# A change to a kernel

A Trainium2 kernel in raw Bass. Each change is traced through the code before it is run; then its result is given, and at the end why.

## The inputs

From the reference program:

~~~python
kernel_name = 'mk_gnn_resnorm_d2_gnn_r8_48f0ff'
~~~

The reference program's inputs, by name, type and shape:

~~~text
x: float32 [6250, 128]
src: int32 [206250]
dst: int32 [206250]
edge_attr_64: float32 [206250, 64]
L0_gnn_W_pre: float32 [320, 128]
L0_gnn_b_pre: float32 [128]
L0_gnn_W_post1: float32 [1664, 128]
L0_gnn_b_post1: float32 [128]
L0_gnn_W_post2: float32 [128, 128]
L0_gnn_b_post2: float32 [128]
L1_gnn_gcn_w: float32 [128, 128]
L1_gnn_gcn_b: float32 [128]
L1_gnn_gat_w: float32 [128, 256]
L1_gnn_att_src: float32 [2, 128]
L1_gnn_att_dst: float32 [2, 128]
L1_gnn_gat_b: float32 [128]
L1_gnn_ln_gamma: float32 [128]
L1_gnn_ln_beta: float32 [128]
~~~

## The kernel

This version passes the check below. Parts that the changes do not touch are left out, as marked.

~~~python
from contextlib import ExitStack
import concourse.bass as bass
from concourse import mybir
F32 = mybir.dt.float32
BF16 = mybir.dt.bfloat16
F16 = mybir.dt.float16
I32 = mybir.dt.int32
ALU = mybir.AluOpType
ACT = mybir.ActivationFunctionType
ds = bass.ds
N = 6250
E = 206250
NP = 6400
NB = NP // 128
# ... lines 15 to 19 left out
W = 32
# ... lines 21 to 28 left out
WD = 6
DW = 30
DB = WD * DW
# ... lines 32 to 39 left out
KW = 64 + W
GROUPS = [(g * 512, min(512, NP - g * 512)) for g in range((NP + 511) // 512)]
# ... lines 42 to 76 left out
def build(nc, d, out, upto=99):
    with ExitStack() as top:
        def sem(name):
            return top.enter_context(nc.semaphore(name))
        def sbt(stack, name, shape, dt=F32):
            return stack.enter_context(nc.sbuf_tensor(name, shape, dt))
        def pst(stack, name, shape, dt=F32):
            return stack.enter_context(nc.psum_tensor(name, shape, dt))
# ... lines 85 to 102 left out
        acc = sbt(top, "acc", [128, 5, NP])
# ... lines 104 to 115 left out
        with ExitStack() as ph:
            xT = acc[:, 0, :]
# ... lines 118 to 139 left out
            pw = [pst(ph, f"pw{k}", [128, 512]) for k in range(4)]
            pb = [pst(ph, f"pb{k}", [128, 512]) for k in range(2)]
# ... lines 142 to 180 left out
            def _(e):
# ... lines 182 to 198 left out
                e.memset(acc[:, 1:5, :], 0.0).then_inc(p_z, 1)
# ... lines 200 to 263 left out
            def _(e):
                ch = Chain(e, p_d)
                R = lambda k: rows[0:1, k, 0:NCH]
# ... lines 267 to 275 left out
                Q = lambda k: rows[0:1, k, 0:NPR]
# ... lines 277 to 363 left out
                for b in range(0, NB, 10):
                    e.wait_ge(p_mm, b + 10)
                    ch(e.memset(acc[:, 0, b * 128:(b + 10) * 128], 0.0))
# ... lines 367 to 409 left out
def phase_l0(nc, d, v):
    sbt, pst = v["sbt"], v["pst"]
# ... lines 412 to 415 left out
    acc, baseF, tb = v["acc"], v["baseF"], v["tb"]
    ident, iotaW, nid, onesb = v["ident"], v["iotaW"], v["nid"], v["onesb"]
    Atab, Btab, MM, MD, DF = v["Atab"], v["Btab"], v["MM"], v["MD"], v["DF"]
    with ExitStack() as ph:
        ms = sbt(ph, "ms", [128, 4, 4], I32)
        md = sbt(ph, "md", [128, 4, 8], I32)
        ZR = sbt(ph, "ZR", [128, 4, CH])
        WB = sbt(ph, "WB", [128, 4, 128])
# ... lines 424 to 426 left out
        EE = sbt(ph, "EE", [128, 4, 2, CH])
        oh = sbt(ph, "oh", [128, 4, 8, W])
        ohb = sbt(ph, "ohb", [128, 4, 4, W], BF16)
        ST = sbt(ph, "ST", [128, 2, 2, CH])
        BS = sbt(ph, "BS", [128, 2, 2, CH])
        SN = sbt(ph, "SN", [128, 2, 2, 128])
        I2 = sbt(ph, "I2", [128, 2, W])
        Z = pst(ph, "Z", [128, CH])
        ET = [pst(ph, f"ET{k}", [128, CH]) for k in range(2)]
        SS = pst(ph, "SS", [128, 512])
        SX = pst(ph, "SX", [128, 512])
        BK = [pst(ph, f"BK{k}", [128, CH]) for k in range(2)]
        TT = pst(ph, "TT", [128, 512])
# ... lines 440 to 523 left out
        def _(e):
# ... lines 525 to 562 left out
            def d4(j, S, n, lo, turn, s_out):
# ... lines 564 to 567 left out
                a = acc[:, lo:lo + n, ds(b, W)]
# ... lines 569 to 621 left out
        def _(e):
# ... lines 623 to 625 left out
            def p1(j):
# ... lines 627 to 631 left out
                for s in range(4):
                    mm = e.matmul(Z[:, s * 128:(s + 1) * 128], ZR[0:KW, k, s * 128:(s + 1) * 128], WB[0:KW, k, :],
                                  start=True, stop=True)
                mm.then_inc(s_p1, 1)
            def p2(j):
                q, k = j.slot(2), j.slot(4)
                wait(e, s_sq, j.at(1))
                for s in range(4):
                    mm = e.transpose(ET[q][:, s * 128:(s + 1) * 128], EE[:, k, 0, s * 128:(s + 1) * 128], ident[:, :])
                mm.then_inc(s_p2t, 1)
                wait(e, s_oh, j.at(1))
                for s in range(4):
                    r = 2 * q + s % 2
                    mm = e.matmul(SS[r * W:(r + 1) * W, 0:256], oh[:, k, s, :], EE[:, k, :, s * 128:(s + 1) * 128],
                                  start=(s < 2), stop=(s >= 2))
                mm.then_inc(s_p2, 1)
# ... lines 648 to 659 left out
            def t1(j):
                turn(j)
                wait(e, s_a1, j.at(1))
                for s in range(4):
                    mm = e.matmul(TT[:, W * j.slot(2):W * j.slot(2) + W], onesb[:, :], ohb[:, j.slot(4), s, :], start=(s == 0), stop=(s == 3))
                mm.then_inc(s_t1, 1)
# ... lines 666 to 671 left out
            def p3(j, a):
# ... lines 673 to 675 left out
                for s in range(4):
                    mm = e.transpose(BK[a][:, s * 128:(s + 1) * 128], ST[:, q, a, s * 128:(s + 1) * 128], ident[:, :])
                mm.then_inc(s_p3[a], 1)
# ... lines 679 to 682 left out
            def p4(j):
                q, k = j.slot(2), j.slot(4)
                wait(e, s_a2[1], j.at(1))
                for s in range(4):
                    r = 2 * (1 - q) + s % 2
                    mm = e.matmul(SX[r * W:(r + 1) * W, 0:256], oh[:, k, 4 + s, :], BS[:, q, :, s * 128:(s + 1) * 128],
                                  start=(s < 2), stop=(s >= 2))
                mm.then_inc(s_p4, 1)
            pipeline(e, T, U, D, [(6, p4), (5, p3a), (5, p3b), (1, p1), (5, t1), (7, t2), (3, p2)])
    recycle(nc, used)
def steps(n, stages, before=None):
    for i in range(n + max(lag for lag, _ in stages)):
        if before is not None and i < n:
            before(i)
        for lag, f in stages:
            if 0 <= i - lag < n:
                f(i - lag)
# ... lines 700 to 707 left out
def phase_n1(nc, d, v):
    sbt, pst = v["sbt"], v["pst"]
# ... lines 710 to 713 left out
    acc, ident, ones, dinv = v["acc"], v["ident"], v["ones"], v["dinv"]
    iotaW, nid, RPD = v["iotaW"], v["nid"], v["RPD"]
    X1D, XS, DQ, DEG = v["X1D"], v["XS"], v["DQ"], v["DEG"]
    NG = len(GROUPS)
    with ExitStack() as ph:
# ... lines 719 to 740 left out
        PP = [pst(ph, f"PP{k}", [128, 512]) for k in range(3)]
        PY = pst(ph, "PY", [128, 512])
        TR = [pst(ph, f"TR{k}", [128, 512]) for k in range(2)]
        XT = pst(ph, "XT", [128, 512])
        DG = pst(ph, "DG", [128, 512])
# ... lines 746 to 781 left out
        def _(e):
            e.dma_start(DEG.rearrange("(a n) -> a n", a=1), acc[0:1, 0, :]).then_inc(s_dg, 16)
# ... lines 784 to 801 left out
            def store(g):
# ... lines 803 to 807 left out
                for t, a in ((X1D, x1[:, g % 2, 0:nb, :]), (XS, acc[:, 0, c].rearrange("p (b f) -> p b f", f=128))):
                    e.dma_start(t[c, :].rearrange("(b p) f -> p b f", p=128), a).then_inc(n_o[g % 2], 16)
            steps(NG, [(0, load), (5, store)])
            e.wait_ge(n_rp, 16)
            for k in range(2):
                e.wait_ge(n_o[k], 32 * len(range(k, NG, 2)))
        @blk.vector
        def _(e):
# ... lines 816 to 845 left out
            def a(g):
# ... lines 847 to 854 left out
                ch(e.tensor_tensor(mean[:, q, 0:n], acc[:, 1, c], r, ALU.mult))
                ch(e.tensor_tensor(t(0), acc[:, 2, c], r, ALU.mult))
# ... lines 857 to 863 left out
            def a2(g):
# ... lines 865 to 867 left out
                ch(e.scalar_tensor_tensor(std[:, q, 0:n], acc[:, 0, c], 1.0, std[:, q, 0:n], ALU.min, ALU.mult))
# ... lines 869 to 902 left out
            def f2(g):
# ... lines 904 to 914 left out
                for b in range(nb):
                    o = c.start // 128 + b
                    ch(e.tensor_scalar(acc[:, 0, o * 128:(o + 1) * 128], x1[:, q, b, :], dinv[:, o:o + 1], None, ALU.mult))
                ch.raises(s_f2)
            steps(NG, [(1, a2), (2, dd), (3, ee), (4, f1), (5, f2), (0, a)])
        @blk.scalar
        def _(e):
# ... lines 922 to 945 left out
            def k(g):
                c, n, _ = cols(g)
                e.wait_ge(s_s, g + 1)
                e.copy(acc[:, 1, c], XT[:, 0:n]).then_inc(s_k, 1)
            steps(NG, [(2, h), (4, rs), (6, k), (0, roots)])
        @blk.tensor
        def _(e):
# ... lines 953 to 963 left out
            def r(g):
# ... lines 965 to 969 left out
                for b in range(nb):
                    mm = e.transpose(TR[q][:, b * 128:(b + 1) * 128], rr[:, q, b * 128:(b + 1) * 128], ident[:, :])
                mm.then_inc(s_r, 1)
            def s(g):
# ... lines 974 to 977 left out
                for b in range(nb):
                    o = c.start + b * 128
                    mm = e.transpose(XT[:, b * 128:(b + 1) * 128], acc[:, 0, o:o + 128], ident[:, :])
                mm.then_inc(s_s, 1)
            def b(g):
# ... lines 983 to 986 left out
                agg = (mean[:, q, 0:n], acc[:, 3, c], acc[:, 4, c], std[:, q, 0:n])
# ... lines 988 to 991 left out
                for p, t in ((1, P1[q]), (2, PP[2]), (0, PP[0])):
# ... lines 993 to 996 left out
                    for k in range(4):
                        mm = e.matmul(t[:, 0:n], w1[:, 1 + 4 * p + k, :], agg[k],
                                      start=(p > 0 and k == 0), stop=(k == 3))
                mm.then_inc(s_b, 1)
            steps(NG, [(3, y), (4, r), (6, s), (1, b)])
    recycle(nc, used)
def phase_sum(nc, d, v):
    sbt, pst = v["sbt"], v["pst"]
# ... lines 1005 to 1008 left out
    acc, ident, iotaW = v["acc"], v["ident"], v["iotaW"]
    XS, RPD, VL, WTD, tb, baseF = v["XS"], v["RPD"], v["VL"], v["WTD"], v["tb"], v["baseF"]
    s_sync, s_pool = v["s_sync"], v["s_pool"]
    with ExitStack() as ph:
# ... lines 1013 to 1029 left out
        CP = [pst(ph, f"CP{k}", [128, 512]) for k in range(2)]
        OT = [pst(ph, f"OT{k}", [128, 512]) for k in range(2)]
        S = [pst(ph, f"Sc{k}", [128, 512]) for k in range(2)]
        TV = [pst(ph, f"TV{k}", [128, 512]) for k in range(2)]
        rest = acc[:, 2:5, :].rearrange("p a n -> p (a n)")
        C = [rest[:, k * NB * DB:(k + 1) * NB * DB].rearrange("p (h n) -> p h n", h=NB) for k in range(2)]
        before = rest[:, NB * DB:NB * DB + 4 * NR * RUN]
        R = before[:, 0:2 * NR * RUN].rearrange("p (g n) -> p g n", g=NR)
# ... lines 1038 to 1138 left out
        def _(e):
# ... lines 1140 to 1191 left out
            def total(at, k, n, added):
                wait(e, s_ap, n)
                wait(e, s_ad, added)
                a = acc[:, 1, ds(at, DB)]
# ... lines 1196 to 1205 left out
            def add(x):
# ... lines 1207 to 1210 left out
                a = acc[:, 1, ds(b, W)]
# ... lines 1212 to 1253 left out
                for j in range(DW):
                    w, q = w0 + j, (k0 + j) % 2
                    wait(e, s_pm, w + 1)
                    e.copy(C[b % 2][:, :, j * WD:(j + 1) * WD],
                           CP[q][:, 0:WD * NB].rearrange("p (n h) -> p h n", h=NB)).then_inc(s_ev, 1)
            blocks(e, block)
        @blk.tensor
        def _(e):
            e.sem_inc(s_ap, 2)
            e.wait_ge(s_jt, 1)
            X = entries(e)
            def apply(k, lo, hi):
                for h in range(lo, hi):
                    mm = e.matmul(OT[k][:, 0:DB], acc[:, 0, h * 128:(h + 1) * 128], C[k][:, h, :],
                                  start=(h == 0), stop=(h == NB - 1))
                if hi == NB:
                    mm.then_inc(s_ap, 1)
            def gathered(x):
                k, q = x.slot(4), x.slot(2)
                wait(e, s_oh, x.at(1))
                wait(e, l_g[k], 64 * x.uses(4))
                if not x.first(2):
                    wait(e, s_ad, x.at(-1))
                for s in range(4):
                    m = e.matmul(S[q][:, 0:W], G[:, k, s, :], oh[:, k, s, :], start=(s == 0), stop=(s == 3))
                m.then_inc(s_mm, 1)
            def entry(x):
                if not x.first(2):
                    gathered(Entry(x.i, x.o - 2))
            def block(w0, k0, b, es):
                for j in range(DW):
                    w, k, q = w0 + j, (k0 + j) % 4, (k0 + j) % 2
                    wait(e, s_m1, w + 1)
                    wait(e, s_ev, w + 1)
                    for t in range(2):
                        mm = e.matmul(CP[q][:, 0:WD * NB], O1[:, k, t, :], O2[:, k, t, :], start=(t == 0), stop=(t == 1))
                    mm.then_inc(s_pm, 1)
                    for x in due(j, es):
                        entry(x)
                    if b and j >= 4 and 2 * (j - 4) < NB:
                        if j == 4:
                            wait(e, s_ev, w0 + 2)
                            wait(e, s_ot, w0 // DW)
                        apply((b + 1) % 2, 2 * (j - 4), min(NB, 2 * (j - 3)))
            for o in range(4):
                entry(Entry(0, o))
            for g in range(NR):
                e.wait_ge(s_vm, g + 1)
                e.wait_ge(l_r, 16 * NR)
                if g >= 2:
                    e.wait_ge(s_va, 2 * (g - 1))
                for t in range(2):
                    e.transpose(TV[g % 2][:, t * 128:(t + 1) * 128], vm[:, g, t * 128:(t + 1) * 128], ident[:, :])
                    mm = e.transpose(TV[g % 2][:, 256 + t * 128:256 + (t + 1) * 128],
                                     R[:, g, t * RUN + 1:(t + 1) * RUN:2], ident[:, :])
                mm.then_inc(s_vt, 1)
            blocks(e, block)
            e.wait_ge(s_ev, NW + 2)
            e.wait_ge(s_ot, ND)
            apply((ND - 1) % 2, 0, NB)
            last_entries(e, X, entry)
            for o in range(2):
                gathered(Entry(X, o - 2))
    recycle(nc, used)
def phase_gcn(nc, d, v):
    sem, sbt, pst = v["sem"], v["sbt"], v["pst"]
    acc, ident, ones, dinv = v["acc"], v["ident"], v["ones"], v["dinv"]
    TAB, ADT = v["TAB"], v["ADT"]
    NG = len(GROUPS)
    with ExitStack() as ph:
        gw, gwT, at, gb, w = v["gw"], v["gwT"], v["at"], v["gb"], v["l_gw"]
        vv = sbt(ph, "vv", [128, 3, 2])
        tt = sbt(ph, "tt", [128, 2, 4, 128])
        zz = sbt(ph, "zz", [128, 2, 4, 128])
        ts = sbt(ph, "ts", [128, 4, 4, 130])
        adt = sbt(ph, "adt", [128, 4, 4, 2])
        bn = sbt(ph, "bn2", [128, 4, 6])
        mv = sbt(ph, "mv2", [128, 2, 4, 2])
        rs = sbt(ph, "rs2", [128, 2, 4])
        lr = sbt(ph, "lr", [1, 2, 512])
        Q = [pst(ph, f"Q{k}", [128, 512]) for k in range(2)]
        HT = pst(ph, "HT", [128, 512])
        AB = pst(ph, "AB", [128, 512])
        LR = [pst(ph, f"LR{k}", [128, 512]) for k in range(2)]
        PV = AB[:, 500:504]
        s_one = sem("m_one")
        s_o = [sem(f"m_o{k}") for k in range(4)]
        s_pv = sem("m_pv")
        s_vv = sem("m_vv")
        s_q = sem("m_q")
        s_f1 = sem("m_f1")
        s_rs = sem("m_rs")
        s_f2 = sem("m_f2")
        s_h = sem("m_h")
        s_t = sem("m_t")
        s_c1 = sem("m_c1")
        s_lr = sem("m_lr")
        s_ab = sem("m_ab")
        s_g = sem("m_g")
        s_v = sem("m_v")
        blk = ph.enter_context(nc.Block())
        def cols(g):
            o, n = GROUPS[g]
            return slice(o, o + n), n, n // 128
        @blk.gpsimd
        def _(e):
            e.memset(acc[32:33, 3:5, :], 1.0).then_inc(s_one, 1)
            e.wait_ge(s_one, 1)
        @blk.tensor
        def _(e):
            e.wait_ge(w, 112)
            def score_vectors():
                for h in range(2):
                    for k in range(2):
                        mm = e.matmul(PV[:, 2 * k + h:2 * k + h + 1], gwT[:, h, :], at[:, k, h:h + 1], start=True, stop=True)
                mm.then_inc(s_pv, 1)
            def q(g):
                c, n, nb = cols(g)
                if g >= 2:
                    e.wait_ge(s_f1, g - 1)
                for b in range(nb):
                    mm = e.matmul(Q[g % 2][:, b * 128:(b + 1) * 128], acc[:, 1, c.start + b * 128:c.start + (b + 1) * 128],
                                  gw[:, :], start=True, stop=True)
                mm.then_inc(s_q, 1)
            def t(g):
                c, n, nb = cols(g)
                e.wait_ge(s_h, g + 1)
                if g >= 1:
                    e.wait_ge(s_c1, g)
                for b in range(nb):
                    mm = e.transpose(HT[:, b * 128:(b + 1) * 128], ts[:, g % 4, b, 0:128], ident[:, :])
                mm.then_inc(s_t, 1)
            def a(g):
                c, n, nb = cols(g)
                e.wait_ge(s_c1, g + 1)
                e.wait_ge(s_vv, 1)
                if g >= 1:
                    e.wait_ge(s_g, g)
                for b in range(nb):
                    e.matmul(AB[:, b * 4:b * 4 + 4], acc[:, 1, c.start + b * 128:c.start + (b + 1) * 128],
                             vv[:, 0:2, :].rearrange("p k h -> p (k h)"), start=True, stop=True)
                for h in range(2):
                    mm = e.matmul(LR[h][0:1, 0:n], vv[:, 2, h:h + 1], acc[:, 1, c], start=True, stop=True)
                mm.then_inc(s_ab, 1)
            def product(g):
                q(g)
                if g == 0:
                    score_vectors()
            steps(NG, [(0, product), (2, t), (3, a)])
        @blk.vector
        def _(e):
            ch = Chain(e, s_v)
            e.wait_ge(w, 112)
            def f1(g):
                c, n, nb = cols(g)
                q = g % 2
                e.wait_ge(s_q, g + 1)
                for b in range(nb):
                    o = c.start // 128 + b
                    ch(e.scalar_tensor_tensor(tt[:, q, b, :], Q[q][:, b * 128:(b + 1) * 128], dinv[:, o:o + 1],
                                              gb[:, 0, :], ALU.mult, ALU.add))
                ch.sync()
                for b in range(nb):
                    ch(e.bn_stats(bn[:, b, :], tt[:, q, b, :]))
                ch.sync()
                for b in range(nb):
                    ch(e.bn_aggr(mv[:, q, b, :], bn[:, b, :]))
                ch.sync()
                ch(e.tensor_scalar(rs[:, q, 0:nb], mv[:, q, 0:nb, 1], EPS, None, ALU.add))
                ch.raises(s_f1)
            def f2(g):
                c, n, nb = cols(g)
                q = g % 2
                e.wait_ge(s_rs, g + 1)
                ch(e.reciprocal(rs[:, q, 0:nb], rs[:, q, 0:nb]))
                ch.sync()
                for b in range(nb):
                    ch(e.scalar_tensor_tensor(tt[:, q, b, :], tt[:, q, b, :], mv[:, q, b, 0:1], gb[:, 1, :],
                                              ALU.subtract, ALU.mult))
                ch.sync()
                if g >= 2:
                    e.wait_ge(s_h, g - 1)
                for b in range(nb):
                    ch(e.scalar_tensor_tensor(zz[:, q, b, :], tt[:, q, b, :], rs[:, q, b:b + 1], gb[:, 2, :],
                                              ALU.mult, ALU.add))
                ch.raises(s_f2)
            def gg(g):
                c, n, nb = cols(g)
                q = g % 2
                e.wait_ge(s_ab, g + 1)
                AV = AB[:, 0:4 * nb].rearrange("p (b k) -> p b k", k=4)
                q = g % 4
                if g >= 4:
                    e.wait_ge(s_o[q], 32 * (g // 4))
                ch(e.tensor_copy(ts[:, q, 0:nb, 128:130], AV[:, :, 0:2]))
                ch(e.tensor_copy(adt[:, q, 0:nb, :], AV[:, :, 2:4]))
                e.wait_ge(s_lr, g + 1)
                for h in range(2):
                    ch(e.tensor_tensor(acc[0:1, 3 + h, c], lr[0:1, h, 0:n], LR[h][0:1, 0:n], ALU.max))
                ch.raises(s_g)
            def first(g):
                f1(g)
                if g == 0:
                    e.wait_ge(s_pv, 1)
                    ch(e.tensor_copy(vv[:, 0:2, :].rearrange("p k h -> p (k h)"), PV[:, :]))
                    ch.sync()
                    ch(e.tensor_tensor(vv[:, 2, :], vv[:, 0, :], vv[:, 1, :], ALU.add))
                    ch.raises(s_vv)
            steps(NG, [(1, f2), (0, first), (3, gg)])
        @blk.scalar
        def _(e):
            def r(g):
                nb = cols(g)[2]
                e.wait_ge(s_f1, g + 1)
                e.activation(rs[:, g % 2, 0:nb], rs[:, g % 2, 0:nb], ACT.Sqrt).then_inc(s_rs, 1)
            def h(g):
                nb, q = cols(g)[2], g % 2
                e.wait_ge(s_f2, g + 1)
                if g >= 4:
                    e.wait_ge(s_o[g % 4], 32 * (g // 4))
                    e.wait_ge(s_t, g - 3)
                e.activation(ts[:, g % 4, 0:nb, 0:128], zz[:, q, 0:nb, :], ACT.Silu).then_inc(s_h, 1)
            def c1(g):
                c, n, nb = cols(g)
                e.wait_ge(s_t, g + 1)
                for h in range(2):
                    i = e.copy(acc[:, 1 + h, c], HT[:, 0:n])
                i.then_inc(s_c1, 1)
            def scaled(g):
                _, n, _ = cols(g)
                e.wait_ge(s_ab, g + 1)
                if g >= 1:
                    e.wait_ge(s_g, g)
                for h in range(2):
                    i = e.mul(lr[0:1, h, 0:n], LR[h][0:1, 0:n], 0.2)
                i.then_inc(s_lr, 1)
            def store(g):
                c, n, nb = cols(g)
                q = g % 4
                e.wait_ge(s_g, g + 1)
                e.dma_start(TAB[c, :].rearrange("(b p) f -> p b f", p=128), ts[:, q, 0:nb, :]).then_inc(s_o[q], 16)
                e.dma_start(ADT[c, :].rearrange("(b p) f -> p b f", p=128), adt[:, q, 0:nb, :]).then_inc(s_o[q], 16)
            steps(NG, [(4, store), (2, c1), (1, h), (3, scaled), (0, r)])
            for k in range(4):
                e.wait_ge(s_o[k], 32 * len(range(k, NG, 4)))
def phase_gat(nc, d, v):
    sem, sbt, pst = v["sem"], v["sbt"], v["pst"]
    acc, baseF, tb, iotaW = v["acc"], v["baseF"], v["tb"], v["iotaW"]
    ident, ones, TAB, ADT = v["ident"], v["ones"], v["TAB"], v["ADT"]
    with ExitStack() as ph:
        meta = sbt(ph, "metat", [128, 8, 12], I32)
        G = sbt(ph, "Gt", [128, 8, 4, 130])
        ad = sbt(ph, "ad", [128, 8, 1])
        iob = sbt(ph, "iobt", [128, 2, W])
        neq = sbt(ph, "neqt", [128, 2, 4, W])
        M = sbt(ph, "M", [128, 2, 4, W, 2])
        i2 = sbt(ph, "i2", [128, 2 * W])
        lr = sbt(ph, "lrt", [1, 2, 2 * W])
        TE = sbt(ph, "TE", [128, 2, 256])
        EX = sbt(ph, "EX", [128, 2, 256])
        P = sbt(ph, "P", [128, 2, 256])
        lt = sbt(ph, "lt", [128, 2, 3])
        ln = sbt(ph, "ln", [1, 2, 2, 2 * W])
        df = sbt(ph, "df", [1, 2, 2 * W])
        sc = sbt(ph, "sc", [1, 4, 2 * W])
        nl = sbt(ph, "nl", [128, 2, 1])
        dsum = sbt(ph, "dsum", [128, 4, 1])
        neg = sbt(ph, "neg", [1, 1])
        MT = [pst(ph, f"MT{k}", [128, CH]) for k in range(2)]
        LT = pst(ph, "LT", [128, 512])
        NL = pst(ph, "NL", [128, 512])
        PT = [pst(ph, f"PT{k}", [128, CH]) for k in range(2)]
        SR = [pst(ph, f"SR{k}", [128, 512]) for k in range(2)]
        l_mt = [sem(f"g_mt{k}") for k in range(4)]
        l_g = [sem(f"g_g{k}") for k in range(8)]
        s_iob = sem("g_iob")
        s_nq = sem("g_nq")
        s_m = sem("g_m")
        s_t1 = sem("g_t1")
        s_mx = sem("g_mx")
        s_lt0 = sem("g_lt0")
        s_lt = sem("g_lt")
        s_a1 = sem("g_a1")
        s_t2 = sem("g_t2")
        s_ln = sem("g_ln")
        s_l1 = sem("g_l1")
        s_df = sem("g_df")
        s_st = sem("g_st")
        s_lk = sem("g_lk")
        s_sc = sem("g_sc")
        s_t3 = sem("g_t3")
        s_nl = sem("g_nl")
        s_ex = sem("g_ex")
        s_t4 = sem("g_t4")
        s_p = sem("g_p")
        s_t5 = sem("g_t5")
        s_u1 = sem("g_u1")
        s_u = sem("g_u")
        s_i = sem("g_i")
        s_pool = v["s_pool"]
        s_sync = v["s_sync"]
        blk = ph.enter_context(nc.Block())
        U, D = 8, 8
        @blk.sync
        def _(e):
            T = load_T(e, tb, 1)
            def load(j):
                if j.o % 2:
                    return
                k = j.slot(8)
                c = pair_of(e, tb, j)
                bases = base_of(e, tb, j), base_of(e, tb, Entry(j.i, j.o + 1))
                if not j.first(8):
                    wait_sync(e, s_a1, j.at(-6), s_sync)
                    wait_sync(e, s_lt0, j.at(-6), s_sync)
                e.dma_start(meta[:, k:k + 2, :], d["meta"][ds(c, 2), :, :].rearrange("a p s -> p a s")).then_inc(l_mt[k // 2], 16)
                for h in range(2):
                    e.dma_start(ad[:, k + h, :], ADT[ds(bases[h], W), :].rearrange("(a n) h -> a (n h)", a=1).to_broadcast([2, 2 * W])).then_inc(l_mt[k // 2], 16)
            pipeline(e, T, U, D, [(0, load)])
        @blk.gpsimd
        def _(e):
            T = load_T(e, tb, 1)
            def gather(j):
                k = j.slot(8)
                if j.o % 2 == 0:
                    wait(e, l_mt[k // 2], 48 * j.uses(8))
# ... lines 1580 to 1587 left out
        def _(e):
# ... lines 1589 to 1593 left out
            L = lambda b: acc[0:1, 3:5, ds(b, W)]
            UD = lambda b: ((slice(0, 128), acc[:, 1:3, ds(b, W)], 0), (slice(32, 33), acc[32:33, 3:5, ds(b, W)], 4 * W))
# ... lines 1596 to 1628 left out
            def new_max(j):
# ... lines 1630 to 1634 left out
                e.tensor_tensor(lr[:, q, :].rearrange("p (n h) -> p h n", h=2), L(base[0]),
                                LT[0:1, 0:2 * W].rearrange("p (n h) -> p h n", h=2), ALU.max).then_inc(s_l1, 1)
                wait(e, s_l1, j.at(1))
                e.tensor_tensor(ln[:, q, :, :], lr[:, q, :].unsqueeze(1).to_broadcast([1, 2, 2 * W]),
# ... lines 1639 to 1664 left out
        def _(e):
# ... lines 1666 to 1675 left out
            def keep_max(j):
                b = base_of(e, tb, j)
                e.copy(acc[0:1, 3:5, ds(b, W)], ln[:, j.slot(2), 0, :].rearrange("p (n h) -> p h n", h=2)).then_inc(s_st, 1)
# ... lines 1679 to 1730 left out
def phase_n3(nc, d, v, out):
    sem, sbt, pst = v["sem"], v["sbt"], v["pst"]
    acc, ident, X1D = v["acc"], v["ident"], v["X1D"]
    NG, NB, R = len(GROUPS), NP // 128, 3
    with ExitStack() as ph:
# ... lines 1736 to 1749 left out
        H = [[pst(ph, f"H{h}{k}", [128, 512]) for k in range(2)] for h in range(2)]
        DN = pst(ph, "DN", [128, 512])
# ... lines 1752 to 1777 left out
        def _(e):
            for h in range(2):
                e.dma_start(dt[h * NB:(h + 1) * NB, :], acc[32:33, 3 + h, :].rearrange("o (b p) -> o b p", p=128)).then_inc(s_den, 16)
# ... lines 1781 to 1788 left out
            def store(g):
# ... lines 1790 to 1798 left out
            steps(NG, [(0, load), (4, store)])
            for k in range(R):
                e.wait_ge(s_o[k], 16 * len(range(k, NG, R)))
        @blk.tensor
        def _(e):
# ... lines 1804 to 1806 left out
            def mm(g):
# ... lines 1808 to 1812 left out
                for b in range(nb):
                    cc = slice(c.start + b * 128, c.start + (b + 1) * 128)
                    for h in range(2):
                        m = e.matmul(H[h][q][:, b * 128:(b + 1) * 128], acc[:, 1 + h, cc], gw[:, h * 128:(h + 1) * 128],
                                     start=True, stop=True)
                m.then_inc(s_mm, 1)
            steps(NG, [(0, mm)])
        @blk.vector
        def _(e):
# ... lines 1822 to 1874 left out
            steps(NG, [(0, head0), (4, shift), (2, norm0), (1, stats0), (3, stats1)])
        @blk.gpsimd
        def _(e):
# ... lines 1878 to 1889 left out
            steps(NG, [(0, mean), (2, residual)])
        @blk.scalar
        def _(e):
# ... lines 1893 to 1920 left out
            steps(NG, [(0, head1), (4, last), (2, silu), (1, root(0)), (3, root(1))])
# ... lines 1922 to 1968 left out
~~~

## The check

Each version is built for the chip and then run in the instruction-level simulator with its race detector on. The run must end, and the outputs must be finite and agree with the reference within bounds. A version can fail by a data race, a semaphore race, a deadlock, NaN or inf, wrong values, a read of memory that it has not written, or a refusal by the build. The simulator fills memory that was never written with NaN and refuses most reads of bytes that still belong to an earlier tile. The race detector takes semaphore waits and drains, with what follows from them, as order. Queue order serves between TensorE's matmuls and transposes, except in the row-tile case below; on another engine it does not order a compute instruction's write after an earlier compute instruction's read, whatever the distance. It also counts as data races, when nothing orders them, two engines on one PSUM bank and 32-partition quadrant, reads included; two matmuls from different row tiles of one tiling mode into one bank and quadrant; and two Pool instructions in which different Q7 cores both read or both write the same 16 partitions, the cores being counted from each operand's start partition. A wait on an engine's compute instruction covers its earlier compute instructions. Most reads of SBUF or PSUM bytes last written under another tensor's name are refused, padding included.

## Change 1, to the kernel above

~~~diff
--- before.py
+++ after.py
@@ -1334,7 +1334,7 @@
         Q = [pst(ph, f"Q{k}", [128, 512]) for k in range(2)]
         HT = pst(ph, "HT", [128, 512])
         AB = pst(ph, "AB", [128, 512])
-        LR = [pst(ph, f"LR{k}", [128, 512]) for k in range(2)]
+        LR = [[pst(ph, f"LR{k}{h}", [128, 512]) for h in range(2)] for k in range(2)]
         PV = AB[:, 500:504]
         s_one = sem("m_one")
         s_o = [sem(f"m_o{k}") for k in range(4)]
@@ -1387,13 +1387,13 @@
                 c, n, nb = cols(g)
                 e.wait_ge(s_c1, g + 1)
                 e.wait_ge(s_vv, 1)
-                if g >= 1:
-                    e.wait_ge(s_g, g)
-                for b in range(nb):
-                    e.matmul(AB[:, b * 4:b * 4 + 4], acc[:, 1, c.start + b * 128:c.start + (b + 1) * 128],
+                if g >= 2:
+                    e.wait_ge(s_g, g - 1)
+                for b in range(nb):
+                    e.matmul(AB[:, (g % 2 * 4 + b) * 4:(g % 2 * 4 + b) * 4 + 4], acc[:, 1, c.start + b * 128:c.start + (b + 1) * 128],
                              vv[:, 0:2, :].rearrange("p k h -> p (k h)"), start=True, stop=True)
                 for h in range(2):
-                    mm = e.matmul(LR[h][0:1, 0:n], vv[:, 2, h:h + 1], acc[:, 1, c], start=True, stop=True)
+                    mm = e.matmul(LR[g % 2][h][0:1, 0:n], vv[:, 2, h:h + 1], acc[:, 1, c], start=True, stop=True)
                 mm.then_inc(s_ab, 1)
             def product(g):
                 q(g)
@@ -1441,15 +1441,15 @@
                 c, n, nb = cols(g)
                 q = g % 2
                 e.wait_ge(s_ab, g + 1)
-                AV = AB[:, 0:4 * nb].rearrange("p (b k) -> p b k", k=4)
-                q = g % 4
+                AV = AB[:, g % 2 * 16:g % 2 * 16 + 4 * nb].rearrange("p (b k) -> p b k", k=4)
+                k, q = g % 2, g % 4
                 if g >= 4:
                     e.wait_ge(s_o[q], 32 * (g // 4))
                 ch(e.tensor_copy(ts[:, q, 0:nb, 128:130], AV[:, :, 0:2]))
                 ch(e.tensor_copy(adt[:, q, 0:nb, :], AV[:, :, 2:4]))
                 e.wait_ge(s_lr, g + 1)
                 for h in range(2):
-                    ch(e.tensor_tensor(acc[0:1, 3 + h, c], lr[0:1, h, 0:n], LR[h][0:1, 0:n], ALU.max))
+                    ch(e.tensor_tensor(acc[0:1, 3 + h, c], lr[0:1, h, 0:n], LR[k][h][0:1, 0:n], ALU.max))
                 ch.raises(s_g)
             def first(g):
                 f1(g)
@@ -1485,7 +1485,7 @@
                 if g >= 1:
                     e.wait_ge(s_g, g)
                 for h in range(2):
-                    i = e.mul(lr[0:1, h, 0:n], LR[h][0:1, 0:n], 0.2)
+                    i = e.mul(lr[0:1, h, 0:n], LR[g % 2][h][0:1, 0:n], 0.2)
                 i.then_inc(s_lr, 1)
             def store(g):
                 c, n, nb = cols(g)
~~~

### Trace

1. The diff, hunk by hunk, all in `phase_gcn`.
- Hunk 1: `LR` grows from two PSUM tensors to four, `LR{k}{h}`, each `[128, 512]` fp32.
- Hunk 2: in TensorE's `a(g)`, the wait becomes `s_g >= g - 1` for `g >= 2`, where it was `s_g >= g` for `g >= 1`. The `AB` output columns start at `(g % 2 * 4 + b) * 4`, and the row matmuls write `LR[g % 2][h]`.
- Hunk 3: VectorE's `gg(g)` reads `AB[:, g % 2 * 16 : g % 2 * 16 + 4 * nb]` and `LR[k][h]` with `k = g % 2`.
- Hunk 4: ScalarE's `scaled(g)` reads `LR[g % 2][h]`. Its waits are unchanged.

2. PSUM space. A `[128, 512]` fp32 tensor takes 2048 bytes per partition. The phase holds `Q0`, `Q1`, `HT`, `AB` and four `LR`: 8 × 2048 = 16384 bytes. The Trainium skill, "PSUM — Partial Sum Buffer", gives 8 banks of 2 KiB per partition, so the total meets the limit exactly. The earlier phases open their PSUM tensors on their own `ph` stacks, and `phase_sum` holds eight at once (`CP`, `OT`, `S`, `TV`, two each). That leaves room for at most zero banks on `top`. The allocation fits, each `LR` fills its own bank, and `AB` remains a single bank.

3. Indices. NP = 6400 gives 13 groups, g = 0..12. Groups 0..11 have n = 512 and nb = 4; group 12 has n = 256 and nb = 2.
- g = 0: writes columns 0..15, `gg` reads 0..15.
- g = 1: writes 16..31, reads 16..31.
- g = 7: 16..31 on both sides.
- g = 12: b = 0, 1 writes 0..7, and `AV` is 0..7.
Writer and reader agree, and `PV` at 500..503 stays clear of both halves. All four matmuls carry `start=True, stop=True`, so no accumulation group is open when another clears the bank's written-bits. Clearing bits leaves the data of the other half in place.

4. First writes under the new names. `LR00` and `LR01` are first written by `a(0)`, `LR10` and `LR11` by `a(1)`, partition 0, columns `0:n`. Both readers wait `s_ab >= g + 1`, raised by the last matmul of `a(g)`, and read only `[0:1, 0:n]`. The operands are as legal as before: TensorE writes fp32 PSUM, `e.mul` reads PSUM on ScalarE, and `tensor_tensor` takes one PSUM input. No read precedes its write.

5. Is the reuse of `LR` ordered under the weaker wait? `a(g)` overwrites `LR[g % 2]`, last read by `scaled(g - 2)` and `gg(g - 2)`. `ch.raises(s_g)` ends each `gg`; the body of `Chain` is left out, and the unchanged `e.wait_ge(s_g, g + 1)` in `store(g)` fixes the count at one per group. So `s_g >= g - 1` means `gg(g - 2)` has ended. That `gg` waited `s_lr >= g - 1`, which covers `scaled(g - 2)`. For g = 2 the wait is `s_g >= 1`, after `gg(0)`; for g = 12 it is `s_g >= 11`, after `gg(10)`. Meanwhile the readers of group g − 1 use the other pair of banks. The line `e.wait_ge(s_g, g - 1)` closes this.

6. ScalarE against VectorE on `LR` and `lr`. `gg(g)` reads `LR[k][h]` after `e.wait_ge(s_lr, g + 1)`. `scaled(g)` rewrites the single `lr` buffer after `e.wait_ge(s_g, g)`, which the diff keeps. Both orders hold.

7. Are the bytes of `AB` ordered? `a(g)` overwrites the half last read by `gg(g - 2)`, and step 5's wait covers that read. `PV` is read in `first(0)` before `s_vv` rises, and every `a(g)` waits `s_vv >= 1`. By address there is no overlap in flight.

8. Is the bank of `AB` ordered? `a(1)` writes columns 16..31 on all 128 partitions, and `gg(0)` copies columns 0..15 on all 128 partitions: one bank, all four quadrants, two engines. The same PSUM page states that a TensorE write and a VectorE read in one bank and quadrant collide even at disjoint columns, and that the guard must go by bank, not by address. The removed `e.wait_ge(s_g, g)` was that guard. `a(1)` now waits only `s_c1 >= 2` and `s_vv >= 1`, so an order must come through another chain.

9. The queues by hand, from `steps`, with 13 + 3 iterations on TensorE and VectorE.
- TensorE, trip i: `product(i)`, `t(i - 2)`, `a(i - 3)`. Trip 3: q(3), t(1), a(0). Trip 4: q(4), t(2), a(1).
- VectorE, trip i: `f2(i - 1)`, `first(i)`, `gg(i - 3)`. Trip 3: f2(2), f1(3), gg(0). Trip 4: f2(3), f1(4), gg(1).
- ScalarE, trip i: `store(i - 4)`, `c1(i - 2)`, `h(i - 1)`, `scaled(i - 3)`, `r(i)`. Trip 3: c1(1), h(2), scaled(0), r(3). Trip 4: store(0), c1(2), h(3), scaled(1), r(4).

10. The latest waits on TensorE's queue up to `a(1)`, tested against `gg(0)`; `s_vv` rises in `first(0)`, before it.
- `q(4)`: `s_f1 >= 3`, raised by f1(2) in VectorE's trip 2, before gg(0).
- `t(2)`: `s_h >= 3`, raised by h(2) in ScalarE's trip 3. That waited `s_f2 >= 3`, raised by f2(2), which precedes gg(0) in trip 3.
- `t(2)` and `a(1)`: `s_c1 >= 2`, raised by c1(1) in ScalarE's trip 3. The first ScalarE wait on `s_g` is in `store(0)`, trip 4, after both c1(1) and h(2).
None of these follows gg(0). In the other direction, gg(0) waits `s_ab >= 1` before its two copies, which covers `a(0)` and earlier TensorE work only; `a(1)` comes later. Neither access is ordered after the other.

11. A middle trip. `a(6)` in trip 9 waits `s_g >= 5`, so gg(4). It also waits `s_c1 >= 7`: c1(6) stands in ScalarE's trip 8 behind `store(4)`, which waited `s_g >= 5`, again gg(4). `t(7)` waits for h(7), also trip 8, whose `s_f2 >= 8` comes from f2(7), ahead of gg(5) in VectorE's trip 8. So gg(5) reading 16..31 is unordered with `a(6)` writing 0..15. At the end, `a(12)` waits `s_g >= 11` and c1(12), behind `store(10)`; gg(11) is again uncovered. The gap recurs in every group from 1 on.

12. Semaphores and progress. No increment is added or removed, and the changed wait is met by a smaller count from the same single raiser, VectorE. A weaker wait adds no cycle, so no deadlock arises, and with VectorE as the single raiser of `s_g` the changed wait brings no semaphore race.

13. Weighing. The build should accept eight banks. Indices, first writes and the `LR` rotation are sound. The one fault is the `AB` bank: TensorE's writes in `a(1)` and VectorE's copies in `gg(0)` share a bank and its quadrants with no semaphore chain between them. The missing order is a property of the waits, so it does not depend on timing. The forecast is a data race of the PSUM bank kind, first between `a(1)` and `gg(0)`.

Verdict before the run: it fails with a data race (chance of passing: 4 in 100).

### Result

The version failed with a data race.

~~~text
PsumBankConflict: PSUM bank conflict (core 0): DVE READ(AB) and the earlier PE WRITE(AB) both use PSUM bank 3, partitions 0-31, and nothing orders them: the earlier instruction is PE instruction #15720 and engine DVE is only synchronized with PE instructions through #15708.
Prior Instruction I-9447 :  PE Matmult out=[dt.float32@AB_set+28:[[512, 128], [1, 4]]] in=[dt.float32@vv_set:[[6, 128], [1, 4]], dt.float32@acc_set+7296:[[32000, 128], [1, 128]]] start_tensor_calc=True stop_tensor_calc=True tile_size=(128, 128) tile_position=(0, 0) 
Current Instruction I-9772 : DVE TensorCopy wait:S[m_ab]>=1 out=[dt.float32@ts_set+128:[[2080, 128], [130, 4], [1, 2]]] in=[dt.float32@AB_set:[[512, 128], [4, 4], [1, 2]]]  update:S[m_v]++1
~~~

## Trying a fix

Steps 8 and 10 found this: `AB_set+28` is `a(1)`, b = 3, PE #15720, while `gg(0)`'s copy knows PE only through #15708. The `AB` matmuls need `s_g >= g` again; placing it after the `LR` matmuls preserves their earlier start and adds no bank.

~~~diff
--- before.py
+++ after.py
@@ -1390,9 +1390,11 @@
                 if g >= 2:
                     e.wait_ge(s_g, g - 1)
-                for b in range(nb):
-                    e.matmul(AB[:, (g % 2 * 4 + b) * 4:(g % 2 * 4 + b) * 4 + 4], acc[:, 1, c.start + b * 128:c.start + (b + 1) * 128],
-                             vv[:, 0:2, :].rearrange("p k h -> p (k h)"), start=True, stop=True)
                 for h in range(2):
-                    mm = e.matmul(LR[g % 2][h][0:1, 0:n], vv[:, 2, h:h + 1], acc[:, 1, c], start=True, stop=True)
+                    e.matmul(LR[g % 2][h][0:1, 0:n], vv[:, 2, h:h + 1], acc[:, 1, c], start=True, stop=True)
+                if g >= 1:
+                    e.wait_ge(s_g, g)
+                for b in range(nb):
+                    mm = e.matmul(AB[:, (g % 2 * 4 + b) * 4:(g % 2 * 4 + b) * 4 + 4], acc[:, 1, c.start + b * 128:c.start + (b + 1) * 128],
+                                  vv[:, 0:2, :].rearrange("p k h -> p (k h)"), start=True, stop=True)
                 mm.then_inc(s_ab, 1)
             def product(g):
~~~

Each `AB` write now follows `gg(g - 1)`, and `gg(g)` waits for the last `AB` matmul, so the bank is ordered both ways. That matmul now raises `s_ab`, still once per group, and covers the earlier `LR` matmuls. `gg(g - 1)` needs only `s_ab >= g` and `s_lr >= g`, so no cycle forms. The `LR` banks rotate under `s_g >= g - 1`. The total stays at eight banks, which the build accepted. A hidden second fault is the remaining risk. Chance of passing: 95 in 100.

The patched version passed the check.

The run confirms that the build accepts the patch and that the check finds no race, deadlock or wrong value; it was not run on a chip. It cures the fault but gives up overlap of the `AB` matmuls with all of `gg(g - 1)`, not just its copies, so alternating columns no longer frees them. The forecast's "needs only" is false: from `gg(4)` on, `gg` also waits on `s_o[q]`, raised by the store four groups earlier; that store waits on an earlier `s_g`, so no cycle forms.

## Why change 1 failed

The rule comes from the Trainium skill, "PSUM — Partial Sum Buffer": two engines on one bank and quadrant need an order even at disjoint columns. Before the change, `e.wait_ge(s_g, g)` for `g >= 1` held all of `a(g)` until `gg(g - 1)` ended.

A chip can be harmed when the two overlap in time: the page reports `PSUM_COLLISION`, status 1004, and wrong data for the reader, less of it for a small footprint (not run on a chip).

The trace in hindsight. The forecast before the first run was right. Step 8 decided it by asking about the bank rather than the bytes of `AB`, and step 10 showed that no wait up to `a(1)` follows `gg(0)`. Step 5 rested on the left-out body of `Chain` for one `s_g` count per group, and the patch's wait for `s_g >= g` rests on it too. Step 2 inferred that the left-out lines hold no PSUM on `top`; the build's acceptance bears that out. The patched version keeps the `LR` rotation under the wait of step 5, and it passed. The later gaps of step 11 follow from the code, but no message shows them; the restored wait covers them too.

To carry over. When a change double-buffers a PSUM tensor by columns and relaxes the writer's wait by one group, check whether both halves lie in one bank and quadrant; if so, accesses to the two halves by different engines, reads included, still need an order between them.
